# A change to a kernel

A Trainium2 kernel in raw Bass. Each change is traced through the code before it is run; then its result is given, and at the end why.

## The inputs

From the reference program:

~~~python
kernel_name = 'mk_decoder_preln_d1_seqx_r4_8a4c88'
~~~

The reference program's inputs, by name, type and shape:

~~~text
x: float32 [4, 1024, 256]
ctx_1024: float32 [4, 154, 256]
L0_attn_W_in: float32 [256, 1024]
L0_attn_conv_w: float32 [512, 4]
L0_attn_conv_b: float32 [512]
L0_attn_W_x: float32 [512, 32]
L0_attn_W_dt: float32 [512, 512]
L0_attn_b_dt: float32 [512]
L0_attn_A_log: float32 [512, 16]
L0_attn_D: float32 [512]
L0_attn_W_out: float32 [512, 256]
L0_xattn_hW: float32 [256, 256]
L0_xattn_hb: float32 [256]
L0_xattn_cW: float32 [256, 256]
L0_xattn_cb: float32 [256]
L0_xattn_qW: float32 [256, 256]
L0_xattn_qb: float32 [256]
L0_xattn_kW: float32 [256, 256]
L0_xattn_kb: float32 [256]
L0_xattn_vW: float32 [256, 256]
L0_xattn_vb: float32 [256]
L0_xattn_oW: float32 [256, 256]
L0_xattn_ob: float32 [256]
L0_ffn_norm_weight: float32 [256]
L0_ffn_gate_weight: bfloat16 [8, 256]
L0_ffn_gate_bias: bfloat16 [8]
L0_ffn_mlp1_weight: bfloat16 [8, 512, 256]
L0_ffn_mlp1_bias: bfloat16 [8, 512]
L0_ffn_mlp2_weight: bfloat16 [8, 256, 256]
L0_ffn_mlp2_bias: bfloat16 [8, 256]
~~~

## The kernel

This version passes the check below. Parts that the changes do not touch are left out, as marked.

~~~python
from contextlib import ExitStack
import concourse.bass as bass
from concourse import mybir
F32 = mybir.dt.float32
BF16 = mybir.dt.bfloat16
U32 = mybir.dt.uint32
ACT = mybir.ActivationFunctionType
ALU = mybir.AluOpType
AX_X = mybir.AxisListType.X
P = 128
HALF = 512
EPS = 1e-5
# ... lines 13 to 15 left out
def decoder_layer(nc, t, out):
    B, S, D = t["x"].shape
    DI = t["W_dt"].shape[0]
    N = t["A_log"].shape[1]
# ... lines 20 to 24 left out
    DK, CT, TT = D // P, DI // P, S // P
    NH = S // HALF
    TH = TT // NH
    KEYS = LK // 2
    ALLK = B * LK
    assert NH == 2 and DK == 2 and I == 2 * P and LK % 2 == 0 and KEYS <= P and E * NH == N
    bd = nc.dram_tensor("b_rows", (B * N, S), F32, kind="Internal").ap()
# ... lines 32 to 39 left out
    with ExitStack() as ctx:
# ... lines 41 to 47 left out
        w_x = sb("w_x", [P, CT, 2 * N])
        conv_w = sb("conv_w_sb", [P, CT, KTAPS])
        chan = sb("chan", [P, 3, CT])
        a_neg = sb("a_neg", [P, CT * N])
# ... lines 52 to 75 left out
        c_tok = sb("c_tok", [P, TT, N])
        stage = sb("stage", [P, TT, DI])
        xn_a = stage[:, :, D:2 * D]
        xn_c = stage[:, :, 0:D]
# ... lines 80 to 99 left out
        evicted = work[:, 9216:10240].rearrange("p (e t) -> p e t", e=2)
# ... lines 101 to 103 left out
        bc_sb = work[0:2 * N, 6912:6912 + S]
# ... lines 105 to 139 left out
        ctxT, cT, kT = (part(DK * ALLK).rearrange("p (k f) -> p k f", k=DK) for _ in range(3))
        vT = ctxT
        fbias = part(4 * DK).rearrange("p (n k) -> p n k", n=4)
        bq = part(DK).rearrange("p (k n) -> p k n", n=1)
        o_row = part(D)
        ob_row = part(D)[0:1, :]
        a_log = part(CT * N)
        bias1_raw = wbc[:, 0, 0:E * 2].bitcast(BF16)
        bias2_raw = wbc[:, 1, 0:D // 2].bitcast(BF16)
        kq_all = part(DK * ALLK).rearrange("p (b k f) -> p b k f", b=B, k=DK)
        k_row = part(ALLK)[0:1, :]
        vo_all = dt[:, :, :].rearrange("p a s -> p (a s)")[0:KEYS, E * D:E * D + 2 * B * D]
        assert o[0] <= NORM_AT
        w2_raw = dt[:, :, :].rearrange("p a d -> p (a d)")[:, 0:E * D].bitcast(BF16)
# ... lines 154 to 161 stand in the diff
            else:
                bank = HT_BANKS + (d % 2) * 2 if alone else HT_BANKS
            return ps[:, bank:bank + 2, :].rearrange("p a t -> p (a t)")
        w_first = sem("w_first")
        w_early = sem("w_early")
        w_fold = sem("w_fold")
        w_late = sem("w_late")
        passed = sem("passed")
        consts = sem("consts")
        shift_set = sem("shift_set")
        act_scaled = sem("act_scaled")
        dve_scaled = sem("dve_scaled")
        fold_ready = sem("fold_ready")
        fold_kept = sem("fold_kept")
# ... lines 176 to 208 left out
        hT_ready = sem("hT_ready")
        hT_used = sem("hT_used")
        evict_ready = sem("evict_ready")
        evict_added = sem("evict_added")
# ... lines 213 to 244 left out
        def x_jobs(tiles):
            return [("X", d, c) for d in tiles for c in halves]
# ... lines 247 to 255 left out
        tail = ([("B", 0, c) for c in halves] + [("C", 0, 0)] + steps[0:2] + tiles_of("N", 0) + steps[2:3] +
                tiles_of("N", 1) + steps[3:4] + [("G", 0, 0)] + steps[4:6] + [("CT", 0, c) for c in halves] + steps[6:])
# ... lines 258 to 261 left out
        late_banks = {**dict(zip(steps, (2, 3, 4, 5, 6, 7, 0, 1))),
                      **{("N", k, c): (6, 0)[c] + k for c in halves for k in range(DK)}, ("G", 0, 0): 0,
                      ("CT", 0, 0): 0, ("CT", 0, 1): 1}
        kinds_a = ("T", "X", "B", "C", "S")
        act_late = both("PT") + [("B", 0, c) for c in halves] + both("N") + [("CT", 0, c) for c in halves]
# ... lines 267 to 270 left out
        class Phase:
# ... lines 272 to 280 left out
            def bank(self, job):
                return ps[:, self.banks[self.jobs.index(job)], :]
            def wait_mm(self, eng, job):
                eng.wait_ge(mm_ready, self.before[0] + self.jobs.index(job) + 1)
            def wait_taken(self, eng, job):
                by_dve = job in self.taken[1]
                eng.wait_ge(dve_freed if by_dve else act_freed,
                            self.before[1 + by_dve] + self.taken[by_dve].index(job) + 1)
            def wait_bank(self, eng, job):
                i = self.jobs.index(job)
# ... lines 291 to 299 left out
        def phase_between(b):
            if isinstance(b, int) and b == 0:
                return Phase(None, 0, False, True, [0, 0, 0])
            before = [n + (b - 1) * m for n, m in zip(total_a, total_both)]
            if isinstance(b, int):
                return Phase(b - 1, None, True, False, before)
            return Phase(b - 1, b, True, True, before)
        def wait_apart(eng, sem, value):
            eng.wait_ge(sem, value)
            eng.sem_inc(passed, 1)
        FOLD_LOADS = 6 + 1 + 1 + 4
        fold_jobs = ([("WQH", k, 0) for k in range(DK)] + [("c", k, c) for k in range(DK) for c in range(2)] +
                     [("k", k, c) for k in range(DK) for c in range(2)] +
                     [("v", k, c) for k in range(DK) for c in range(2)] +
                     [("KQ", k, c) for k in range(DK) for c in range(2)] +
                     [("KROW", 0, c) for c in range(2)] + [("WQO", k, 0) for k in range(DK)] +
                     [("OROW", 0, 0)] + [("VO", i, 0) for i in range(2 * B)])
        KCH = ALLK // 2
        assert KCH <= HALF
        FOLD_BANK = 4 + CT * NH
        def fold_at(job):
            return fold_jobs.index(job) + 1
# ... lines 322 to 328 stand in the diff
            for hf in range(2):
                for par in range(2):
                    body(hf, 0, par, par == 0)
                with eng.Fori(1, ITS) as it:
                    for par in range(2):
                        body(hf, it, par, False)
        STORE_CREDIT = 16
        block = ctx.enter_context(nc.Block())
        def over_rows(eng, phases, loop):
            phases(phase_between(0))
            loop(0, None)
            with eng.Fori(1, B) as b:
                phases(phase_between(b))
                loop(b, b - 1)
# ... lines 343 to 345 left out
        def _(sp):
            def load_x(b, dst, loaded):
                for c in halves:
                    sp.dma_start(dst[:, c * TH:(c + 1) * TH, :],
                                 x_rows[bass.ds(b * S + c * HALF, HALF), :].rearrange("(a p) d -> p a d", p=P)
# ... lines 351 to 359 left out
            sp.dma_start(a_log.rearrange("p (k n) -> p k n", n=N),
# ... lines 361 to 379 left out
            def load_b(b, hf, it, par):
                wait_apart(sp, dbu_ready, state(b, hf, it, par) * CT + CT)
                sp.dma_start(b_bcs[par].rearrange("p (o t) -> p o t", o=1),
                             bd[bass.ds(state(b, hf, it, par), 1), :].partition_broadcast(P)
                             ).then_inc(b_loaded[par], 16)
            def phases(ph):
                r, b = ph.c_row, ph.a_row
                if r is not None:
                    wait_apart(sp, dbu_ready, (r + 1) * (N * CT) + DBU_CREDIT)
                    wait_apart(sp, hT_ready, (r + 1) * (N * TT) + HT_READY_CREDIT)
# ... lines 390 to 393 left out
                if r is not None and b is not None:
                    ph.wait_mm(sp, ("Y", CT - 1, NH - 1))
                    sp.sem_inc(passed, 1)
                    load_x(b, xn_a, x_in)
                if r is not None:
                    ph.wait_taken(sp, ("V", TT - 1, 0))
                    sp.dma_start(x2d[bass.ds(r * S, S), :].rearrange("(a p) d -> p a d", p=P),
                                 xt[:, :, :]).then_inc(x2_stored, 16)
                if b is not None:
                    sp.dma_start(kq[:, :, :], kqd[bass.ds(b * P, P), :].rearrange("p (k f) -> p k f", k=DK)
                                 ).then_inc(kv_loaded, 16)
                    sp.dma_start(vo[:, :, :], vod[bass.ds(b * KEYS, KEYS), :].rearrange("p (k f) -> p k f", k=2)
                                 ).then_inc(kv_loaded, 16)
                    sp.dma_start(rows[0:1, 0:LK], k_rowd[bass.ds(b, 1), :]).then_inc(kv_loaded, 16)
                    ph.wait_taken(sp, ("B", 0, NH - 1))
                    sp.dma_start(bd[bass.ds(b * N, N), :], bc_sb[0:N, :]).then_inc(b_stored, 16)
# ... lines 410 to 415 left out
                if r is not None:
                    ph.wait_taken(sp, ("CT", 0, NH - 1))
                    sp.dma_start(combd[bass.ds(r * E, E), :], rows[32:32 + E, :]).then_inc(comb_stored, 16)
                    wait_apart(sp, comb_stored, r * 16 + 16)
            def loop(b, bp):
                def load_res(hf):
                    wait_apart(sp, out_stored, (bp * 2 + hf) * 16 + STORE_CREDIT)
                    sp.dma_start(res[:, :, :],
                                 x2d[bass.ds(bp * S + hf * HALF, HALF), :].rearrange("(a p) d -> p a d", p=P)
                                 ).then_inc(res_loaded, 16)
                def store_out(hf):
                    wait_apart(sp, out_ready, bp * 2 + hf + 1)
                    sp.dma_start(out_rows[bass.ds(bp * S + hf * HALF, HALF), :].rearrange("(a p) d -> p a d", p=P),
# ... lines 429 to 431 left out
                def loads(hf, first, last, opening=False):
                    with sp.Fori(first, last) as it:
                        for par in range(2):
                            if b is not None and not opening:
                                load_b(b, hf, it, par)
                            if bp is not None:
                                wait_apart(sp, aw_ready, state(bp, hf, it, par) - 1 + EX_CREDIT)
                                sp.dma_start(wbc[:, par:par + 1, :],
                                             combd[bass.ds(bp * E + it * 2 + par, 1),
# ... lines 441 to 443 left out
                loads(0, 1, ITS)
                loads(1, 0, 2)
                if bp is not None:
                    store_out(0)
                loads(1, 2, ITS - 1)
                if bp is not None:
                    load_res(1)
                loads(1, ITS - 1, ITS)
                if bp is not None:
                    store_out(1)
            sp.sem_inc(out_stored, STORE_CREDIT)
            over_rows(sp, phases, loop)
            sp.wait_ge(out_stored, B * 2 * 16 + STORE_CREDIT)
        @block.gpsimd
# ... lines 458 to 464 stand in the diff
            pool.memset(ones, 1.0).then_inc(consts, 1)
            pool.memset(minus_half[:, :], -0.5).then_inc(consts, 1)
            pool.iota(iota[:, 0, :], [[1, E]], base=0, channel_multiplier=0,
                      allow_small_or_imprecise_dtypes=True).then_inc(consts, 1)
            pool.wait_ge(consts, 1)
            pool.affine_select(out=ident[:, :], in_=ident[:, :], compare_op=ALU.not_equal, fill=1.0, base=0,
                               pattern=[[-1, P]], channel_multiplier=1).then_inc(consts, 1)
            pool.wait_ge(consts, 5)
            pool.tensor_copy(ident16[:, :], ident[:, :]).then_inc(consts, 1)
            def norm_scale(n, row, c):
                tiles = slice(c * TH, (c + 1) * TH)
                pool.wait_ge(ve_ready[n], row * NH + c + 1)
                pool.tensor_tensor(rstd[:, tiles], ve[:, tiles], minus_half[:, tiles], ALU.pow
                                   ).then_inc(rstd_ready[n], 1)
            def phases(ph):
# ... lines 480 to 494 left out
                if b is not None:
                    ph.wait_mm(pool, ("T2" if r is not None else "T", DK - 1, NH - 1))
                    pool.sem_inc(passed, 1)
                    pool.memset(stage[:, :, :], 0.0).then_inc(y_zeroed, 1)
# ... lines 499 to 502 left out
                if b is not None:
                    pool.wait_ge(b_loaded[0], b * (2 * ITS) * 16 + 16)
                    for i, job in enumerate(steps):
# ... lines 506 to 508 left out
                            ph.wait_taken(pool, job)
                            pool.tensor_tensor(dtu[:, d, cols], dt[:, d, cols], xc[:, d, cols],
                                               ALU.mult).then_inc(dtu_ready[0], 1)
                        if c == NH - 1:
                            pool.wait_ge(dtu_ready[0], b * LAST_STEP + min(i + 1, LAST_STEP))
                            if i == LAST_STEP:
                                pool.wait_ge(dtu_ready[1], b + 1)
                            state_product(b * N, 0, d)
            def state_product(w, par, d):
                pool.wait_ge(hT_ready, (w - 1) * TT + HT_READY_CREDIT)
                pool.tensor_tensor(slot(par, d), dtu[:, d, :], b_bcs[par], ALU.mult).then_inc(dbu_ready, 1)
            def loop(b, bp):
                def weigh(hf, it, par):
                    ex_a = gated_a[1 - par]
                    pool.wait_ge(wbc_loaded[1 - par], (bp * 2 * ITS + hf * ITS + it) * 16 + 16 * par)
# ... lines 524 to 542 stand in the diff
                    return
                pool.wait_ge(y_zeroed, b + 1)
# ... lines 545 to 556 stand in the diff
            act.dma_start(hwb[:, :, D:D + 1], t["hb"].rearrange("(k p o) -> p k o", p=P, o=1),
                          allow_slow_non_contiguous=True).then_inc(w_fold, 16)
            act.dma_start(ctxT, t["ctxT"].rearrange("(k p) f -> p k f", p=P)).then_inc(w_fold, 16)
            for i, name in enumerate(("qb", "cb", "kb", "vb")):
                act.dma_start(fbias[:, i, :], t[name].rearrange("(k p) -> p k", p=P),
                              allow_slow_non_contiguous=True).then_inc(w_fold, 16)
            act.dma_start(ob_row, t["ob"].rearrange("(a f) -> a f", a=1)).then_inc(w_fold, 16)
            def scale_weights():
                act.wait_ge(w_early, 4 * 16)
                act.activation(a_neg[:, :], a_log, ACT.Exp).then_inc(act_scaled, 1)
                act.wait_ge(act_scaled, 1)
                act.activation(a_neg[:, :], a_neg[:, :], ACT.Copy, scale=-1.0).then_inc(act_scaled, 1)
                act.activation(w_out[:, :, :], w_out[:, :, :], ACT.Copy, scale=0.5).then_inc(act_scaled, 1)
            def keep_folded(first, last_one):
                act.wait_ge(w_fold, (FOLD_LOADS + 1) * 16)
                for i in range(first, min(last_one, len(fold_jobs))):
                    what, k, c = fold_jobs[i]
                    bank = ps[:, (FOLD_BANK + i) % 8, :]
                    keys = slice(c * KCH, (c + 1) * KCH)
                    act.wait_ge(fold_ready, i + 1)
                    if what == "WQH":
                        act.activation(wqh[:, k, :], bank[:, 0:D], ACT.Copy)
                        last = act.activation(bq[:, k, :], bank[:, D:D + 1], ACT.Identity, bias=fbias[:, 0, k:k + 1])
                    elif what in "ckv":
                        dst = {"c": cT, "k": kT, "v": vT}[what]
                        last = act.activation(dst[:, k, keys], bank[:, 0:KCH], ACT.Identity,
                                              bias=fbias[:, 1 + "ckv".index(what), k:k + 1])
                    elif what == "KQ":
                        last = act.activation(kq_all[:, c * (B // 2):(c + 1) * (B // 2), k, :],
                                              bank[:, 0:KCH].rearrange("p (b f) -> p b f", b=B // 2), ACT.Copy)
                    elif what == "KROW":
                        last = act.activation(k_row[:, keys], bank[0:1, 0:KCH], ACT.Copy)
                    elif what == "WQO":
                        last = act.activation(w_qo[:, k, :], bank[:, 0:D], ACT.Copy)
                    elif what == "OROW":
                        last = act.activation(o_row[0:1, :], bank[0:1, 0:D], ACT.Copy)
                    else:
                        last = act.activation(vo_all[:, k * D:(k + 1) * D], bank[0:KEYS, 0:D], ACT.Copy)
                    last.then_inc(fold_kept, 1)
            def phases(ph):
                r, b = ph.c_row, ph.a_row
                def conv_in(d):
                    for c in halves:
                        ph.wait_mm(act, ("X", d, c))
                        act.activation(xp[:, d % 2, PAD + c * HALF:PAD + (c + 1) * HALF],
                                       ph.bank(("X", d, c)), ACT.Copy).then_inc(act_freed, 1)
# ... lines 603 to 618 left out
                def experts_in(c):
                    for _, k, _ in tiles_of("N", c):
                        ph.wait_mm(act, ("N", k, c))
                        act.activation(nfT[:, k, c * HALF:(c + 1) * HALF],
                                       ph.bank(("N", k, c)).bitcast(BF16)[:, 0:HALF], ACT.Copy
                                       ).then_inc(act_freed, 1)
                def keep_normed(kind, dst, c):
                    for job in tiles_of(kind, c):
                        ph.wait_mm(act, job)
                        act.activation(dst[:, job[1], c * HALF:(c + 1) * HALF], ph.bank(job), ACT.Copy
                                       ).then_inc(act_freed, 1)
                def score_exps(c):
                    act.wait_ge(negm_ready, r * NH + c + 1)
                    for job in tiles_of("Q", c):
                        a = job[1]
                        act.activation(probs[:, a, :], ph.bank(job)[:, 0:LK], ACT.Exp,
                                       scale=float(D) ** -0.5, bias=negm[:, a:a + 1], accum_out=rsum[:, a:a + 1]
                                       ).then_inc(act_freed, 1)
                if r is not None:
                    for c in halves:
                        for job in tiles_of("Z", c):
                            d = job[1]
                            ph.wait_mm(act, job)
                            act.activation(dt[:, d, c * HALF:(c + 1) * HALF], ph.bank(job), ACT.Tanh, scale=0.5
# ... lines 643 to 657 left out
                if r is not None:
# ... lines 659 to 661 left out
                    for c in halves:
                        for job in tiles_of("PT", c):
                            ph.wait_mm(act, job)
                            act.activation(probsT[0:KEYS, job[1], c * HALF:(c + 1) * HALF],
                                           ph.bank(job)[0:KEYS, :], ACT.Copy).then_inc(act_freed, 1)
                if b is not None:
# ... lines 668 to 675 left out
                    for c in halves:
                        ph.wait_mm(act, ("B", 0, c))
                        act.activation(bc_sb[:, c * HALF:(c + 1) * HALF], ph.bank(("B", 0, c))[0:2 * N, :], ACT.Copy
# ... lines 679 to 702 left out
                if r is not None:
                    for c in halves:
                        ph.wait_mm(act, ("CT", 0, c))
                        act.activation(rows[32:32 + E, c * HALF:(c + 1) * HALF], ph.bank(("CT", 0, c))[0:E, :],
                                       ACT.Copy).then_inc(act_freed, 1)
# ... lines 708 to 716 left out
                if b is None:
                    ph.wait_all_taken(act)
                else:
                    if r is not None:
                        wait_apart(act, x2_stored, b * 16)
                        wait_apart(act, x16_ready, b * TT)
                        wait_apart(act, b_stored, b * 16 + 16)
            def decay(b, alone, hf, it, par, d, opening=False, back=1):
                wait_apart(act, scan_done, state(b, hf, it, par) * CT + (d + 1 - (2 if alone or opening else back))
                           + SCAN_CREDIT)
                act.activation(decay_in(d, alone, opening), dt[:, d, :], ACT.Exp,
                               scale=a_neg[:, bass.ds(it * 2 + (d * N + hf * (N // 2) + par), 1)]
                               ).then_inc(exp_ready, 1)
            def loop(b, bp):
# ... lines 731 to 744 stand in the diff
                    def relu():
                        wait_apart(act, p1_ready, s * 4 + (j * 2 + 1))
                        act.activation(bank, bank, ACT.Relu, scale=-1.0,
                                       bias=bias1[:, bass.ds(it * 8 + (par * 4 + j), 1)]).then_inc(both_gate, 1)
                    def tanh_neg():
                        wait_apart(act, both_gate, s * 2 + (j + 1))
                        act.activation(gate_t[:, j, :], bank, ACT.Tanh, scale=-ALPHA / 2, bias=shift[:, 1:2]
                                       ).then_inc(both_tanh, 1)
                        wait_apart(act, both_tanh, s * 2 + (j + 1))
                        act.activation(bank, bank, ACT.Identity, bias=shift[:, 0:1]).then_inc(both_neg, 1)
                    return relu, tanh_neg
                def linear_in(hf, it, par, j):
                    bank = ps[:, LINEAR_BANK, :]
                    wait_apart(act, p1_ready, state(bp, hf, it, par) * 4 + (j * 2 + 2))
                    act.activation(bank, bank, ACT.Relu, scale=-1.0,
                                   bias=bias1[:, bass.ds(it * 8 + (par * 4 + 2 + j), 1)]).then_inc(both_linear, 1)
                def clip(n):
                    bank = ps[:, LINEAR_BANK, :]
                    wait_apart(act, both_linear, n)
                    act.activation(bank, bank, ACT.Relu, scale=-1.0, bias=shift[:, 2:3]).then_inc(both_clipped, 1)
                def body(hf, it, par, first):
                    if bp is not None:
                        s = state(bp, hf, it, par)
                        chains = [gate_chain(hf, it, par, j) for j in range(2)]
                    if hf == 0 and first:
                        if bp is not None:
                            for part in chains[0]:
                                part()
                            decay(b, False, 0, 0, 1, 0, back=2)
                            linear_in(hf, it, par, 0)
                            clip(s * 2 + 1)
                            for part in chains[1]:
                                part()
                            linear_in(hf, it, par, 1)
# ... lines 779 to 785 stand in the diff
                    if bp is not None:
                        for part in chains[0]:
                            part()
                    decay(b, bp is None, hf, it, par, 2)
                    if bp is not None:
                        linear_in(hf, it, par, 0)
                        clip(s * 2 + 1)
                        chains[1][0]()
# ... lines 794 to 799 stand in the diff
                    s = state(bp, hf, it, par)
                    n = state(0, hf, it, par)
                    col = it * 8 + par * 4
                    for j in range(2):
                        if j == 0:
                            wait_apart(act, u_ready, n - 1 + EX_CREDIT)
                        wait_apart(act, p1_ready, s * 4 + (j * 2 + 1))
                        act.activation(ex_g[:, j, :], ps[:, GATE_BANK, :], ACT.Relu, scale=-1.0,
                                       bias=bias1[:, bass.ds(col + j, 1)]).then_inc(g_ready, 1)
                        if j == 0:
                            wait_apart(act, a_ready, n - 1 + EX_CREDIT)
                        wait_apart(act, p1_ready, s * 4 + (j * 2 + 2))
                        act.activation(ex_l[:, j, :], ps[:, LINEAR_BANK, :], ACT.Relu, scale=-1.0,
                                       bias=bias1[:, bass.ds(col + (2 + j), 1)]).then_inc(l_ready, 1)
                    wait_apart(act, g_ready, n * 2 + 3)
                    act.activation(ex_t, ex_g, ACT.Tanh, scale=-ALPHA / 2, bias=shift[:, 1:2]
                                   ).then_inc(t_ready, 1)
                if b is None:
                    with act.Fori(0, 2) as hf:
                        for it in range(ITS):
                            for par in range(2):
# ... lines 821 to 829 stand in the diff
            links = {"a": 0, "c": 0}
            LINKS_A, LINKS_C = 4, 21
            def link(ph, kind, ins):
                row, per_row = (ph.a_row, LINKS_A) if kind == "a" else (ph.c_row, LINKS_C)
                n = links[kind] % per_row + 1
                links[kind] += 1
                ins.then_inc(chain[kind], 1)
                wait_apart(dve, chain[kind], row * per_row + n)
            dve.sem_inc(scan_done, SCAN_CREDIT)
            dve.sem_inc(hT_used, HT_CREDIT)
            dve.sem_inc(a_ready, EX_CREDIT)
            dve.sem_inc(u_ready, EX_CREDIT)
            dve.sem_inc(both_u, HALF_CREDIT)
            dve.sem_inc(both_a, HALF_CREDIT)
            dve.sem_inc(mix_taken, 1)
            def norm_stats(ph, n, src, c):
                kind, row = ("a", ph.a_row) if n == 0 else ("c", ph.c_row)
                tiles = range(c * TH, (c + 1) * TH)
                if n == 0:
                    dve.wait_ge(x_in[c], row * 16 + 16)
                for a in tiles:
                    ins = dve.bn_stats(stats[:, a, :], src[:, a, :])
                link(ph, kind, ins)
                for a in tiles:
# ... lines 854 to 862 left out
            def phases(ph):
# ... lines 864 to 898 left out
                def score_max(c):
                    tiles = slice(c * TH, (c + 1) * TH)
# ... lines 901 to 904 left out
                    dve.tensor_scalar(negm[:, tiles], mx[:, tiles], -(float(D) ** -0.5), None, ALU.mult
                                      ).then_inc(negm_ready, 1)
                def mean_square(c):
                    tiles = slice(c * TH, (c + 1) * TH)
                    dve.wait_ge(ssq_ready, r * TT + (c + 1) * TH)
                    dve.tensor_scalar(ve[:, tiles], ssq[:, tiles], 1.0 / D, EPS, ALU.mult, ALU.add
# ... lines 911 to 958 left out
                if r is not None:
                    for c in halves if b is not None else (1,):
                        score_max(c)
                    for c in halves:
                        tiles = slice(c * TH, (c + 1) * TH)
                        ph.wait_taken(dve, ("Q", c * TH + TH - 1, 0))
                        link(ph, "c", dve.reciprocal(rinv[:, tiles], rsum[:, tiles]))
                        for a in range(TT)[tiles]:
# ... lines 967 to 981 left out
                if b is not None:
# ... lines 983 to 991 left out
                    dve.tensor_copy(c_tok[:, :, :],
                                    ph.bank(("C", 0, 0)).rearrange("p (a n) -> p a n", n=2 * N)[:, 0:TT, N:2 * N]
# ... lines 994 to 998 left out
                if b is not None:
                    alone = r is None
                    def opening_scan(d):
                        scan(b * N, 0, d, decay_in(d, alone, not alone))
# ... lines 1003 to 1034 left out
            def scan(w, par, d, decays):
                dve.wait_ge(exp_ready, w * CT + d + 1)
                dve.wait_ge(dbu_ready, w * CT + d + 1 + DBU_CREDIT)
# ... lines 1038 to 1068 left out
            def loop(b, bp):
                def accumulate(hf, it, par, a):
                    w = state(b, hf, it, par) - 1
                    n = it * 2 + (hf * (N // 2) + par - 1)
                    dve.wait_ge(hT_ready, w * TT + (a + 1 + HT_READY_CREDIT))
                    dve.scalar_tensor_tensor(stage[:, a, :], ps[:, a % HT_BANKS, :], c_tok[:, a, bass.ds(n, 1)],
                                             stage[:, a, :], ALU.mult, ALU.add).then_inc(hT_used, 1)
                def finalize(hf, part):
# ... lines 1077 to 1079 left out
                    if part == 0:
                        dve.wait_ge(p2_ready, state(bp, hf, ITS - 1, 1) + 1 + EX_CREDIT)
                        dve.wait_ge(res_loaded, (bp * 2 + hf) * 16 + 16)
                        dve.tensor_copy(mix[:, first_half], ps[:, 6, :])
                    elif part == 1:
                        dve.tensor_copy(mix[:, last_half], ps[:, 7, :]).then_inc(mix_taken, 1)
                    elif part == 2:
                        dve.wait_ge(mix_taken, bp * 2 + hf + 2)
                        dve.tensor_tensor(mix[:, :], mix[:, :], flat16, ALU.add).then_inc(mix_added, 1)
                    elif part == 3:
# ... lines 1090 to 1094 left out
                def gate_product(s, j):
                    wait_apart(dve, both_neg, s * 2 + j + 1)
                    dve.scalar_tensor_tensor(gate_t[:, j, :], gate_t[:, j, :], 1.0, ps[:, GATE_BANK, :],
                                             ALU.add, ALU.mult).then_inc(both_u, 1)
                def linear_product(s, par, j):
# ... lines 1100 to 1103 left out
                    dve.scalar_tensor_tensor(gated_a[par][:, j, :], ps[:, LINEAR_BANK, :], 1.0 - LIMIT,
                                             gate_t[:, j, :], ALU.add, ALU.mult).then_inc(both_a, 1)
                def body(hf, it, par, first):
                    second = hf == 1 and isinstance(it, int) and par == 1
                    after = hf == 0 and isinstance(it, int) and it == 0
                    w = state(b, hf, it, par)
                    if bp is not None:
                        s = state(bp, hf, it, par)
# ... lines 1112 to 1117 left out
                    accumulate(hf, it, par, 2)
                    accumulate(hf, it, par, 3)
# ... lines 1120 to 1122 left out
                        linear_product(s - 1, 1 - par, 1)
                    if bp is not None and second:
                        finalize(0, 0)
                        finalize(0, 1)
                    scan(w, par, 1, decay_in(1, bp is None))
                    accumulate(hf, it, par, 4)
                    accumulate(hf, it, par, 5)
                    if bp is not None:
                        gate_product(s, 0)
                        if second:
                            finalize(0, 2)
                    scan(w, par, 2, decay_in(2, bp is None))
                    accumulate(hf, it, par, 6)
                    if bp is not None:
                        linear_product(s, par, 0)
# ... lines 1138 to 1144 stand in the diff
                            finalize(0, 4)
                def expert_only(hf, it, par, first):
                    second = hf == 1 and isinstance(it, int) and par == 1
                    s = state(bp, hf, it, par)
                    n = state(0, hf, it, par)
                    ex_g, ex_t, ex_l, ex_a = ex_sets[par]
                    if second:
                        finalize(0, 0)
                        finalize(0, 1)
                    wait_apart(dve, t_ready, n + 1)
                    dve.tensor_scalar(ex_g, ex_g, LIMIT, None, ALU.subtract).then_inc(neg_ready, 1)
                    dve.wait_ge(l_ready, n * 2 + 3)
                    dve.tensor_scalar(ex_l, ex_l, 2 * LIMIT, -1.0, ALU.min, ALU.mult).then_inc(lin_ready, 1)
                    wait_apart(dve, neg_ready, n + 1)
                    dve.scalar_tensor_tensor(ex_t, ex_t, 1.0, ex_g, ALU.add, ALU.mult).then_inc(u_ready, 1)
                    wait_apart(dve, p2_ready, s - 1 + EX_CREDIT)
                    wait_apart(dve, lin_ready, n + 1)
                    dve.wait_ge(u_ready, n + 1 + EX_CREDIT)
                    dve.scalar_tensor_tensor(ex_a, ex_l, 1.0 + LIMIT, ex_t, ALU.add, ALU.mult
                                             ).then_inc(a_ready, 1)
                    dve.wait_ge(wbc_loaded[par], (bp * 2 * ITS + hf * ITS + it) * 16 + 16)
                    dve.wait_ge(a_ready, n + 1 + EX_CREDIT)
                    dve.tensor_tensor(ex_a, ex_a, wbc[:, par:par + 1, :].broadcast_to([P, 2, HALF]),
                                      ALU.mult).then_inc(aw_ready, 1)
                    if second:
                        for part in range(2, 5):
                            finalize(0, part)
                if b is None:
                    turns(dve, expert_only)
                else:
# ... lines 1175 to 1181 stand in the diff
                        finalize(1, part)
            over_rows(dve, phases, loop)
            assert links == {"a": LINKS_A * 2, "c": LINKS_C * 2}
        @block.tensor
        def _(pe):
            pe.sem_inc(p2_ready, EX_CREDIT)
            pe.sem_inc(hT_ready, HT_READY_CREDIT)
            def fold(ph):
                pe.wait_ge(w_fold, (FOLD_LOADS + 1) * 16)
                pe.wait_ge(consts, 6)
                for i, (what, k, c) in enumerate(fold_jobs):
                    bank = ps[:, (FOLD_BANK + i) % 8, :]
                    cols = slice(k * P, (k + 1) * P)
                    keys = slice(c * KCH, (c + 1) * KCH)
# ... lines 1196 to 1223 left out
                ph.wait_bank(pe, job)
                for a in range(TH):
                    mm = pe.transpose(ph.bank(job)[:, a * P:(a + 1) * P], src[:, c * TH + a, k * P:(k + 1) * P],
                                      idn[:, :])
                mm.then_inc(mm_ready, 1)
            def phases(ph):
                r, b = ph.c_row, ph.a_row
                if r is None:
                    pe.wait_ge(consts, 6)
                for job in ph.jobs:
                    {"Z": job_z, "Y": job_y, "O": job_o, "T": job_t, "X": job_x, "T2": job_t2, "Q": job_q,
                     "PT": job_pt, "V": job_v, "B": job_b, "C": job_c, "S": job_s, "N": job_n, "G": job_g,
                     "CT": job_ct}[job[0]](ph, r, b, job)
            def job_z(ph, r, b, job):
# ... lines 1238 to 1249 stand in the diff
            def job_o(ph, r, b, job):
                a = job[1]
                ph.wait_bank(pe, job)
                if a == 0:
                    pe.wait_ge(act_scaled, 3)
                pe.wait_ge(w_out_loaded, r * 16 + 16)
                for count in gated:
                    pe.wait_ge(count, r * CT + (a // TH + 1) * (CT // 2))
                product(ph.bank(job)[:, 0:D], [(xc[:, d, a * P:(a + 1) * P], w_out[:, d, :])
                                               for d in range(CT)]).then_inc(mm_ready, 1)
            def job_t(ph, r, b, job):
                pe.wait_ge(xn_a_ready, b * TT + (job[2] + 1) * TH)
                transposes(ph, job, xn_a, ident)
            def job_x(ph, r, b, job):
# ... lines 1264 to 1301 left out
            def job_b(ph, r, b, job):
# ... lines 1303 to 1310 left out
                product(ph.bank(job)[0:2 * N, :], [(w_x[:, d, :], xc[:, d, c * HALF:(c + 1) * HALF])
                                                   for d in range(CT)]).then_inc(mm_ready, 1)
            def job_c(ph, r, b, job):
                ph.wait_bank(pe, job)
                ph.wait_taken(pe, ("B", 0, NH - 1))
                pe.sem_inc(passed, 1)
                for a in range(TT):
                    mm = pe.transpose(ph.bank(job)[:, a * 2 * N:(a + 1) * 2 * N], bc_sb[:, a * P:(a + 1) * P],
                                      ident[0:2 * N, 0:2 * N])
# ... lines 1320 to 1334 left out
            def job_g(ph, r, b, job):
                pe.wait_ge(w_late, 7 * 16)
                ph.wait_bank(pe, job)
                ph.wait_taken(pe, ("N", DK - 1, NH - 1))
# ... lines 1339 to 1351 left out
            def up_product(hf, it, par, j, g):
                wcol = (it * 2 + par) * (DK * 2 * I) + (j * P + g * I)
                for k in range(DK):
                    mm = pe.matmul(ps[:, GATE_BANK + g, :], w1[:, bass.ds(wcol + k * 2 * I, P)],
                                   nfT[:, k, hf * HALF:(hf + 1) * HALF], start=(k == 0), stop=(k == DK - 1))
                mm.then_inc(p1_ready, 1)
            def up_products(hf, it, par, j):
                n = state(0, hf, it, par) * 2 + j
                pe.wait_ge(g_ready, n + 1)
                up_product(hf, it, par, j, 0)
                pe.wait_ge(l_ready, n + 1)
                up_product(hf, it, par, j, 1)
            def loop(b, bp):
                if bp is not None:
                    pe.wait_ge(dve_scaled, 5)
# ... lines 1367 to 1376 stand in the diff
                        mm.then_inc(hT_ready, 1)
                def bias_product(hf):
                    pe.wait_ge(mix_taken, bp * 2 + hf + 1)
                    if b is None and hf == 0:
                        phase_between(B).wait_taken(pe, ("CT", 0, NH - 1))
                    for a in range(TH):
                        tok = slice((hf * TH + a) * P, (hf * TH + a + 1) * P)
                        pe.matmul(ps[:, 6 + a // 2, (a % 2) * D:(a % 2 + 1) * D], rows[32:32 + E, tok],
                                  bias2[32:32 + E, :], start=(a % 2 == 0), stop=True, skip_group_check=True)
                def down_products(s, par, col, tiles=(0, 1)):
                    ex_a = ex_sets[par][3] if b is None else gated_a[par]
                    for j in tiles:
                        if j == 0:
                            pe.wait_ge(aw_ready, s + 1 + EX_CREDIT)
                        for a in range(TH):
                            mm = pe.matmul(ps[:, 6 + a // 2, (a % 2) * D:(a % 2 + 1) * D],
                                           ex_a[:, j, a * P:(a + 1) * P], w2[:, bass.ds(col + j * D, D)],
# ... lines 1394 to 1397 left out
                def down(hf, it, par, tiles):
                    s = state(bp, hf, it, par)
                    if not isinstance(it, int) or par >= lag:
                        down_products(s - lag, (par - lag) % 2, it * (4 * D) + (par - lag) * 2 * D, tiles)
                    elif hf == 1:
                        down_products(s - lag, (par - lag) % 2, (E + par - lag) * 2 * D, tiles)
                def up(hf, it, par, j, g):
                    taken = both_a if g else both_u
                    pe.wait_ge(taken, state(bp, hf, it, par) * 2 + (j + HALF_CREDIT))
                    up_product(hf, it, par, j, g)
                def body(hf, it, par, first):
                    def transposes_of(tiles):
                        transpose_states(state(b, hf, it, par) - 1, 1 - par, tiles)
                    if hf == 0 and first:
                        if bp is not None:
                            pe.wait_ge(scan_done, state(b, hf, it, par) * CT + (2 + SCAN_CREDIT))
# ... lines 1414 to 1420 left out
                    if bp is not None:
                        if hf == 0 and isinstance(it, int):
# ... lines 1423 to 1433 left out
                    if bp is not None:
                        up(hf, it, par, 1, 0)
                        if hf == 1 and isinstance(it, int) and par == 1:
# ... lines 1437 to 1440 left out
                def expert_only(hf, it, par, first):
# ... lines 1442 to 1448 left out
                    if hf == 1 and isinstance(it, int) and par == 1:
# ... lines 1450 to 1452 left out
                else:
                    turns(pe, body)
                    transpose_states(state(b, 1, ITS - 1, 1), 1, range(TT))
                if bp is not None:
                    for back in range(lag, 0, -1):
                        down_products(state(bp, 1, ITS - 1, 1) + 1 - back, (2 - back) % 2, (E - back) * 2 * D)
# ... lines 1459 to 1489 left out
~~~

## The check

Each version is built for the chip and then run in the instruction-level simulator with its race detector on. The run must end, and the outputs must be finite and agree with the reference within bounds. A version can fail by a data race, a semaphore race, a deadlock, NaN or inf, wrong values, a read of memory that it has not written, or a refusal by the build. The simulator fills memory that was never written with NaN and refuses most reads of bytes that still belong to an earlier tile.

## Change 1, to the kernel above

~~~diff
--- before.py
+++ after.py
@@ -154,8 +154,10 @@
         ps = ctx.enter_context(nc.psum_tensor("ps", [P, 8, HALF], F32))
         HT_BANKS = 2
         GATE_BANK, LINEAR_BANK = 4, 5
-        EVICTED = 2
+        EARLY, LATE = (0, 1), (TT - 1,)
+        EVICTED = len(EARLY) + len(LATE)
         SUMMED = TT - EVICTED
+        EVICT_BUFFERS = 2
         def decay_in(d, alone, opening=False):
             if opening:
                 bank = (2, 4, 2, 0)[d]
@@ -322,7 +324,8 @@
         def state(b, hf, it, par):
             return b * N + hf * (N // 2) + it * 2 + par
         ITS = N // 4
-        DBU_CREDIT, SCAN_CREDIT, HT_CREDIT, HT_READY_CREDIT = 8, 4, HT_BANKS, 16
+        DBU_CREDIT, SCAN_CREDIT, HT_CREDIT, HT_READY_CREDIT = 8, 4, 1, 16
+        EVICT_CREDIT = 1
         EX_CREDIT = 2
         HALF_CREDIT = 2
         def turns(eng, body):
@@ -458,7 +461,7 @@
         def _(pool):
             pool.sem_inc(dbu_ready, DBU_CREDIT)
             pool.sem_inc(aw_ready, EX_CREDIT)
-            pool.sem_inc(evict_added, EVICTED)
+            pool.sem_inc(evict_added, EVICT_BUFFERS)
             for i, value in enumerate((-LIMIT, ALPHA / 2 * LIMIT, 2 * LIMIT)):
                 pool.memset(shift[:, i:i + 1], value).then_inc(shift_set, 1)
             pool.memset(ident[:, :], 0.0).then_inc(consts, 1)
@@ -524,19 +527,23 @@
                     pool.wait_ge(both_a, state(bp, hf, it, par) * 2 + HALF_CREDIT)
                     pool.tensor_tensor(ex_a, ex_a, wbc[:, 1 - par:2 - par, :].broadcast_to([P, 2, HALF]),
                                        ALU.mult).then_inc(aw_ready, 1)
-                def add_evicted(hf, it, par):
-                    for e in range(EVICTED):
-                        pool.wait_ge(evict_ready, (state(b, hf, it, par) - 1) * EVICTED + e + 1)
-                        pool.tensor_tensor(stage[:, e, :], stage[:, e, :], evicted[:, e, :],
+                def add_evicted(hf, it, par, back, tiles):
+                    for a in tiles:
+                        e = (EARLY + LATE).index(a)
+                        pool.wait_ge(evict_ready, (state(b, hf, it, par) - back) * EVICTED + (e + 1 + EVICT_CREDIT))
+                        pool.tensor_tensor(stage[:, a, :], stage[:, a, :], evicted[:, (par + back + e) % 2, :],
                                            ALU.add).then_inc(evict_added, 1)
                 def body(hf, it, par, first):
                     if hf == 0 and first:
                         return
                     w = state(b, hf, it, par)
                     pool.wait_ge(b_loaded[par], (b * 2 * ITS + hf * ITS + it) * 16 + 16)
+                    second = hf == 0 and isinstance(it, int) and it == 0
                     for d in range(CT):
                         state_product(w, par, d)
-                    add_evicted(hf, it, par)
+                        if d == 0 and not second:
+                            add_evicted(hf, it, par, 2, LATE)
+                    add_evicted(hf, it, par, 1, EARLY)
                     if bp is not None:
                         weigh(hf, it, par)
                 if b is None:
@@ -545,12 +552,14 @@
                 turns(pool, body)
                 if bp is not None:
                     weigh(1, ITS, 0)
-                add_evicted(1, ITS, 0)
+                add_evicted(1, ITS, 0, 2, LATE)
+                add_evicted(1, ITS, 0, 1, EARLY + LATE)
             over_rows(pool, phases, loop)
         @block.scalar
         def _(act):
             act.sem_inc(g_ready, 1)
             act.sem_inc(l_ready, 1)
+            act.sem_inc(evict_ready, EVICT_CREDIT)
             for dst, name in ((qwT, "qWT"), (cwT, "cWT"), (kwT, "kWT"), (vwT, "vWT"), (owT, "oWT")):
                 act.dma_start(dst, t[name].rearrange("(k p) f -> p k f", p=P)).then_inc(w_fold, 16)
             act.dma_start(hwb[:, :, 0:D], t["hW"].rearrange("(k p) f -> p k f", p=P)).then_inc(w_fold, 16)
@@ -731,14 +740,15 @@
                 if bp is not None:
                     act.wait_ge(shift_set, 3)
                     act.wait_ge(dve_scaled, 5)
-                def evict(hf, it, par):
+                def evict(hf, it, par, tiles):
                     w = state(b, hf, it, par) - 1
                     n = it * 2 + (hf * (N // 2) + par - 1)
-                    wait_apart(act, evict_added, w * EVICTED + EVICTED)
-                    for e in range(EVICTED):
-                        wait_apart(act, hT_ready, w * TT + (e + 1 + HT_READY_CREDIT))
-                        act.activation(evicted[:, e, :], ps[:, e % HT_BANKS, :], ACT.Copy,
-                                       scale=c_tok[:, e, bass.ds(n, 1)]).then_inc(evict_ready, 1)
+                    for a in tiles:
+                        e = (EARLY + LATE).index(a)
+                        wait_apart(act, evict_added, w * EVICTED + (e + 1))
+                        wait_apart(act, hT_ready, w * TT + (a + 1 + HT_READY_CREDIT))
+                        act.activation(evicted[:, (par + 1 + e) % 2, :], ps[:, a % HT_BANKS, :], ACT.Copy,
+                                       scale=c_tok[:, a, bass.ds(n, 1)]).then_inc(evict_ready, 1)
                 def gate_chain(hf, it, par, j):
                     s = state(bp, hf, it, par)
                     bank = ps[:, GATE_BANK, :]
@@ -779,7 +789,7 @@
                         return
                     if bp is None or not (hf == 0 and isinstance(it, int) and it == 0):
                         decay(b, bp is None, hf, it, par, 0)
-                    evict(hf, it, par)
+                    evict(hf, it, par, EARLY)
                     if bp is not None:
                         clip(s * 2)
                     decay(b, bp is None, hf, it, par, 1)
@@ -794,6 +804,8 @@
                     decay(b, bp is None, hf, it, par, 3)
                     if bp is not None:
                         chains[1][1]()
+                    evict(hf, it, par, LATE)
+                    if bp is not None:
                         linear_in(hf, it, par, 1)
                 def expert_only(hf, it, par):
                     ex_g, ex_t, ex_l, _ = ex_sets[par]
@@ -821,9 +833,10 @@
                                 expert_only(hf, it, par)
                     return
                 turns(act, body)
-                evict(1, ITS, 0)
+                evict(1, ITS, 0, EARLY)
                 if bp is not None:
                     clip(state(bp, 1, ITS, 0) * 2)
+                evict(1, ITS, 0, LATE)
             over_rows(act, phases, loop)
         @block.vector
         def _(dve):
@@ -1138,7 +1151,6 @@
                         if second:
                             finalize(0, 3)
                     scan(w, par, 3, decay_in(3, bp is None))
-                    accumulate(hf, it, par, 7)
                     if bp is not None:
                         gate_product(s, 1)
                         if second:
@@ -1175,7 +1187,7 @@
                     turns(dve, body)
                     if bp is not None:
                         linear_product(state(bp, 1, ITS, 0) - 1, 1, 1)
-                    for a in range(EVICTED, TT):
+                    for a in range(len(EARLY), TT - len(LATE)):
                         accumulate(1, ITS, 0, a)
                 if bp is not None:
                     for part in range(5):
@@ -1238,12 +1250,15 @@
                 _, d, c = job
                 ph.wait_bank(pe, job)
                 if c == 0 and d < HT_BANKS:
-                    pe.wait_ge(hT_used, r * (N * SUMMED) + (N * SUMMED - HT_BANKS + d + 1 + HT_CREDIT))
+                    if d == 0:
+                        pe.wait_ge(hT_used, r * (N * SUMMED) + (N * SUMMED + HT_CREDIT))
+                    else:
+                        pe.wait_ge(evict_ready, r * (N * EVICTED) + (N * EVICTED + EVICT_CREDIT))
                 product(ph.bank(job), [(w_in[:, k, DI + d * P:DI + (d + 1) * P], xnT[:, k, c * HALF:(c + 1) * HALF])
                                        for k in range(DK)]).then_inc(mm_ready, 1)
             def job_y(ph, r, b, job):
                 if job == ("Y", 0, 0):
-                    pe.wait_ge(evict_added, r * (N * EVICTED) + (N * EVICTED + EVICTED))
+                    pe.wait_ge(evict_added, r * (N * EVICTED) + (N * EVICTED + EVICT_BUFFERS))
                 if job == ("Y", 2, 0):
                     pe.wait_ge(mix_taken, r * 2 + 1)
                 transposes(ph, job, stage, ident)
@@ -1367,10 +1382,12 @@
                 def transpose_states(w, par, tiles):
                     pe.wait_ge(scan_done, w * CT + CT + SCAN_CREDIT)
                     for a in tiles:
-                        if EVICTED <= a < 2 * EVICTED:
-                            pe.wait_ge(evict_ready, w * EVICTED + (a - EVICTED + 1))
+                        if a == 0:
+                            pe.wait_ge(hT_used, w * SUMMED + HT_CREDIT)
+                        elif a <= 1 + len(EARLY):
+                            pe.wait_ge(evict_ready, w * EVICTED + (a - 1 + EVICT_CREDIT))
                         else:
-                            pe.wait_ge(hT_used, w * SUMMED + (a + 1 if a < EVICTED else a - EVICTED + 1))
+                            pe.wait_ge(hT_used, w * SUMMED + (a - 1 - len(EARLY) + HT_CREDIT))
                         for d in range(CT):
                             mm = pe.transpose(ps[:, a % HT_BANKS, d * P:(d + 1) * P],
                                               slot(par, d)[:, a * P:(a + 1) * P], ident[:, :])
~~~

### Trace

1. The hunks in order.
   - Constants: `EARLY=(0,1)`, `LATE=(7,)` (TT=8, as the removed tile-7 accumulate implies). `EVICTED` goes 2→3, `SUMMED` 6→5, and `EVICT_BUFFERS=2` is new.
   - Credits: `HT_CREDIT` goes 2→1 and `EVICT_CREDIT=1` is new. Pool now posts 2 to `evict_added`.
   - Pool: `add_evicted` takes `back` and `tiles`. The late add comes after the first state product, and the tail has new calls.
   - ACT: one credit on `evict_ready`. `evict` takes tiles, its LATE call sits before `linear_in(...,1)`, and the tail has two calls around `clip`.
   - DVE: accumulate 7 is gone, and the tail range is 2..6.
   - PE: `job_z`, `job_y` and `transpose_states` have new waits.

2. Do the bank waits in `transpose_states` cover the previous user of bank a%2? With w=0, credits alone give `hT_used`=1 and `evict_ready`=1.
   - a=0 waits `hT_used` 5w+1, meaning all five sums of earlier states, tile 6 of w-1 included.
   - a=1 waits `evict_ready` 3w+1, meaning tile 7 of w-1 is evicted.
   - a=2 and a=3 wait 3w+2 and 3w+3, which are tiles 0 and 1 of w.
   - a=4..7 wait `hT_used` 5w+2..5w+5, which are tiles 2..5.
   
   Every reader of a bank is finished before its rewrite. This holds at w=0, at a middle w and at the last one.

3. `job_z`: d=0 waits 5N(r+1)+1 on `hT_used` (bank 0, tile 6). d=1 waits 3N(r+1)+1 on `evict_ready` (bank 1, tile 7). Both counts are complete totals with their credit. `job_y` waits `evict_added` 3N(r+1)+2, so all pool sums are in `stage` before the Y transposes. The DVE sums are covered by the Z wait, which comes earlier on the same PE queue.

4. Are the two `evicted` buffers indexed consistently? Eviction number i=3w+e should use i%2=(w+e)%2. ACT has w=state-1, and state has the parity of par, so `(par + 1 + e) % 2` matches. Pool handles state-back, and `(par + back + e) % 2` matches. In the tail (par=0, back=2, e=2) the index is 0, and w=N-2 is even, so it agrees. ACT waits `evict_added` 3w+e+1 = i+1. Less the two credits this is i-1 adds, meaning add i-2, the last reader of that buffer, is done. Reuse is safe.

5. Are the pool's read-modify-writes of one `stage` tile ordered? Add i waits for eviction i, which waited for add i-2. The previous add to the same tile is i-3, so it has completed. The memset is covered by `y_zeroed`.

6. Is the order of pool adds the order of evictions? Body bN+1 does E(0) and skips LATE through `second`. Body bN+2 does L(0), E(1), and so on. The last body, state N-1 of the row, does L(N-3), E(N-2). The tail does L(N-2), E(N-1), L(N-1). No index is missed or repeated. Pool's waits 3w'+e+2 include the one credit.

7. Can the waits form a cycle in a middle trip w? ACT's second early eviction (state w-1, e=1) needs L(w-2), which pool adds in body w after one product. Before that, pool runs `weigh` in body w-1. That needs the linear products of w-2, hence ACT's `clip(s * 2)` in body w-1, already issued. ACT's LATE eviction needs E0(w-1) added, and pool reaches it after products that wait on `b_loaded` and on transposes through w-2. DVE's tile-5 sum, which frees the bank for tile 7, precedes `gate_product(s, 0)`. The printed lines show no cycle here. PE lines 1423 to 1433 are left out.

8. Does the tail keep the same relation? Take b≥1, bp=b-1, and let W=bN+N-1 be the last state.
   - ACT after `turns`: `evict(1, ITS, 0, EARLY)`, then `clip(...)`, then LATE.
   - Pool after `turns`: `weigh(1, ITS, 0)`, then `add_evicted(1, ITS, 0, 2, LATE)`.
   
   At the end of pool's turns the last add is E1(N-2), index 3(W-1)+1. So 3W-1 adds are done, and `evict_added` is 3W+1 with the credits. ACT's e=0 waits 3W+1, which is met. ACT's e=1 waits 3W+2, which needs add L(N-2), pool's next add, behind `weigh`.

9. What does that `weigh` wait for? `pool.wait_ge(both_a, state(bp, hf, it, par) * 2 + HALF_CREDIT)` with it=ITS and hf=1 is 2·(bp·N+N)+2. Less the two credits, all 2N(bp+1) linear products must be done, including j=1 of the final expert state. That one is issued by DVE in its tail: `linear_product(state(bp, 1, ITS, 0) - 1, 1, 1)`. Its waits are in lines 1100 to 1103, left out. Its operand is `ps[:, LINEAR_BANK, :]`, and it must follow the second Relu that ACT's `clip` writes there and counts on `both_clipped`. For this product that clip is `clip(state(bp, 1, ITS, 0) * 2)`, which is queued on ACT behind the blocked eviction e=1. The Trainium skill (PSUM page) says ACT's queue is strict FIFO, so the clip cannot pass.

10. Could another increment open it? `both_a` is raised only by DVE's product and the initial 2. `evict_added` is raised only by pool's adds and its initial 2. Pool's L(N-2) add is behind `weigh` in program order. The ring is ACT e=1 → pool L(N-2) → `weigh` → DVE product → ACT `clip` → ACT e=1. The former tail waited 2W+2 on `evict_added`, meaning 2W adds. The last pool body had supplied those before `weigh`, so the old order was harmless. At b=0 there is no `weigh` and no `clip`, so the first row passes its tail. The batch loop `Fori(1, B)` then meets the ring at b=1.

11. Weighing: bank waits, buffer parity, add order and credits all close. The tail at b=1 blocks on every schedule, since each edge is a counted wait or queue order. The one unprinted edge is the product's wait on its clip. Were it absent, the product would race with the clip over one PSUM bank, and passing code must have it. The forecast is a hang of ACT, pool and DVE at the end of the first row that carries both scan and expert work.

Verdict before the run: it deadlocks (chance of passing: 4 in 100).

### Result

The version deadlocked.

~~~text
DeadlockException: Deadlock detected!
simulate(): machine quiescent with 14 timeline(s) still parked — deadlock:
  Core 0: ACT waits for PL, PL waits for DVE, DVE waits for ACT.
  The program has branches, so an instruction said to be still to come may never run.
  Core 0: ACT is stuck at I-3573 (EventSemaphore, just before kernel.py:750): evict_added (Sem158) is 94 and must be >= 95. PL I-1160 (TensorTensor, kernel.py:534) adds 1 on each pass of its loop, and PL is stuck in that loop at I-1488; 23 more instructions would add to it.
  Core 0: PL is stuck at I-1488 (TensorTensor, kernel.py:528): both_a (Sem165) is 33 and must be >= 34. DVE I-5265 (TensorScalarPtr, kernel.py:1117) adds 1 on each pass of its loop, and DVE is stuck in that loop at I-6047; 15 more instructions would add to it.
  Core 0: DVE is stuck at I-6047 (EventSemaphore, just before kernel.py:1117): both_clipped (Sem163) is 31 and must be >= 32. ACT I-2554 (Activation, kernel.py:774) adds 1 on each p
~~~

## Trying a fix

Steps 8 to 10 found this. With W = 31, ACT's 95 is 3W+2, pool's 34 is `both_a` inside `weigh`, and DVE's 32 is `both_clipped`; the message is cut there. The tail must add LATE before `weigh`, as `body` does.

~~~diff
--- before.py
+++ after.py
@@ -551,7 +551,7 @@
                 pool.wait_ge(y_zeroed, b + 1)
                 turns(pool, body)
+                add_evicted(1, ITS, 0, 2, LATE)
                 if bp is not None:
                     weigh(1, ITS, 0)
-                add_evicted(1, ITS, 0, 2, LATE)
                 add_evicted(1, ITS, 0, 1, EARLY + LATE)
             over_rows(pool, phases, loop)
~~~

The moved add needs only the LATE eviction that ACT's last body issues, and that eviction does not need the tail's `weigh`. It raises `evict_added` to 95, so ACT reaches `clip`, DVE's product runs and `weigh` opens. ACT's final LATE then needs the E0 add, which follows `weigh`. Counts, buffer parity and add order stay as they were. The remaining risk is a fault in later rows that the stall hid. Chance of passing: 88 in 100.

The patched version passed the check.

The run confirms that Pool's late add ahead of `weigh` opens the ring, and no later row hid a second fault; the patched version was not run on a chip. The patch cures the fault and keeps the whole change, giving up only the freedom to start the tail's `weigh` before that add. "The tail must add LATE" is too strong: by the code, ACT's `clip` ahead of its tail evictions would also break the ring, untested.

## Why change 1 failed

A counted wait cannot be met by an increment that is queued behind work which itself waits for an instruction queued behind that wait on the waiter's own engine. The code gives the counts and the order in each queue, and the PSUM page of the Trainium skill gives ACT's strict FIFO.

Before the change, every add that the tail evictions counted lay ahead of that tail's `weigh` in Pool's queue. A chip obeys the same counts and queue order and would hang too; not run.

The trace in hindsight. The forecast of a deadlock was right. Steps 8 to 10 decided it and hold: the count that is one add short, the path through `weigh` and the product to the clip, and the closed ring.

Step 9 and the weighing inferred the product's wait on its clip, because lines 1100 to 1103 are left out; the message confirms that wait. Step 7 left part of the PE body open. The deadlock came only at the tail's counts, so the steady loop had run through b=1, and the patched version, with the same loop, clears that doubt for the later rows.

To carry over. When a change leaves an add for a later trip, recount the code after the loop separately: place that add against every wait ahead of it in its queue, and follow whether that wait needs work queued behind the consumer of the add.
